# A change to a kernel

A Trainium2 kernel in raw Bass. Each change is traced through the code before it is run; then its result is given, and at the end why.

## The inputs

From the reference program:

~~~python
kernel_name = 'mk_seq_postln_d1_jaxref_r8_1f2560'
_drawn_inputs = setup_inputs
def setup_inputs(seed: int=0):
    np.random.seed(seed)
    _w = jnp.asarray
    def _L0_attn_setup():
        import jax, jax.numpy as jnp
        import numpy as np
        import math
        NUM_HEADS = 16
        key = jax.random.key(seed)
        ks = jax.random.split(key, 5)
        B, S, D = (2, 256, 256)
        scale = 1.0 / math.sqrt(D)
        return {'x': jax.random.normal(ks[0], (B, S, D), dtype=jnp.float32), 'Wq': jax.random.normal(ks[1], (D, D), dtype=jnp.float32) * scale, 'Wk': jax.random.normal(ks[2], (D, D), dtype=jnp.float32) * scale, 'Wv': jax.random.normal(ks[3], (D, D), dtype=jnp.float32) * scale, 'Wp': jax.random.normal(ks[4], (D, D), dtype=jnp.float32) * scale}
    _L0_attn_in = _L0_attn_setup()
    def _L0_ffn_setup():
        import jax, jax.numpy as jnp
        import numpy as np
        H, I, E, K = (256, 96, 8, 2)
        NUM_LOADED = 8
        key = jax.random.key(seed)
        ks = jax.random.split(key, 5)
        scale = 0.02
        return {'hidden_states': jax.random.normal(ks[0], (2, 128, H), dtype=jnp.float32), 'router_w': jax.random.normal(ks[1], (E, H), dtype=jnp.float32) * scale, 'gate_w': jax.random.normal(ks[2], (E, I, H), dtype=jnp.float32) * scale, 'up_w': jax.random.normal(ks[3], (E, I, H), dtype=jnp.float32) * scale, 'down_w': jax.random.normal(ks[4], (E, H, I), dtype=jnp.float32) * scale}
    _L0_ffn_in = _L0_ffn_setup()
    _d = {'L0_attn_x': _L0_attn_in['x'], 'L0_attn_Wq': _L0_attn_in['Wq'], 'L0_attn_Wk': _L0_attn_in['Wk'], 'L0_attn_Wv': _L0_attn_in['Wv'], 'L0_attn_Wp': _L0_attn_in['Wp'], 'L0_ffn_router_w': _L0_ffn_in['router_w'], 'L0_ffn_gate_w': _L0_ffn_in['gate_w'], 'L0_ffn_up_w': _L0_ffn_in['up_w'], 'L0_ffn_down_w': _L0_ffn_in['down_w']}
    _x0 = _d['L0_attn_x']
    _d['L0_attn_x'] = jax.random.normal(jax.random.fold_in(jax.random.key(seed), 1), (2, 512, 256), dtype=_x0.dtype)
    del _x0
    return _d
def setup_inputs(seed=0):
    import zlib
    import numpy as np
    out = dict(_drawn_inputs(seed))
    spreads = {}
    factors = {'L0_ffn_router_w': 8.0,
     'L0_ffn_gate_w': 7.777,
     'L0_ffn_up_w': 7.713,
     'L0_ffn_down_w': 7.692}
    for name, (base, spread) in spreads.items():
        noise = np.random.default_rng([zlib.crc32(name.encode()), seed]).standard_normal(out[name].shape)
        drawn = base * np.exp(spread * noise) if base else spread * noise
        out[name] = jnp.asarray(drawn.astype(out[name].dtype))
    for name, factor in factors.items():
        out[name] = (out[name] * factor).astype(out[name].dtype)
    return out
~~~

## The kernel

This version passes the check below. Parts that the changes do not touch are left out, as marked.

~~~python
from contextlib import ExitStack
import concourse.bass as bass
from concourse import mybir
F32 = mybir.dt.float32
F32R = mybir.dt.float32r
BF16 = mybir.dt.bfloat16
U32 = mybir.dt.uint32
ALU = mybir.AluOpType
ACT = mybir.ActivationFunctionType
AX = mybir.AxisListType
P = 128
B, S, D = 2, 512, 256
H, HD = 16, 16
KC = D // P
NT = S // P
QH = 4
NQ = H // QH
G = B * NQ
E, I = 8, 96
EI = E * I
FC = EI // P
EPS = 1e-5
SCALE = HD ** -0.5
MASKED = -1e30
PARTS = ((0, 1, 0), (2, 2, 3))
MAXROW = 96
SLOT = [0, 1, 2, 3, 0, 1, 2, 0]
SLOTS = 4
FILLS = [SLOT[:g + 1].count(SLOT[g]) for g in range(G)]
SEG = [0, 512, 896, 1152]
PTW = 1280
VW = 32
UNITS1 = [(3, [h]) for h in range(4)] + [(2, [h]) for h in range(4)] + [(1, [0, 1]), (1, [2, 3]), (0, [0, 1, 2, 3])]
UNITS2 = [(3 - t, hs) for t, hs in UNITS1]
NU = len(UNITS1)
MASK_MADE = 2
IDENT_MADE = 4
SLOT_MADE = [0, 6, 8, 10]
CONSTS = 12
WARM = 8
CONSTS_ALL = CONSTS + E + 7
MASK_AFTER = [4, 8, 10, 11]
LEAD = NU + 7
def chain(b):
    return [("OTR", b, 0), ("OTR", b, 1), ("Y", b, 0), ("Y", b, 1), ("LN1", b, 0), ("XT", b, 0), ("XT", b, 1),
            ("RL", b, 0), ("RT", b, 0), ("RC", b, 0)]
def make_plan():
    plan = [("PROJ", 0, n) for n in range(4)] + [("V", 0, 0)]
    projections = {2: ("V", 0, 1), 5: ("PROJ", 1, 0), 9: ("PROJ", 1, 1), 14: ("PROJ", 1, 2),
                   LEAD + 4: ("PROJ", 1, 3), LEAD + 12: ("V", 1, 0), LEAD + 16: ("V", 1, 1)}
    links = dict(zip([(5, 2), (5, 4), (5, 6), (5, 8), (6, 0), (6, 2), (6, 4), (6, 6), (6, 8), (7, 1)], chain(0)))
    experts = {(7, 4): ("GU", 0, 0)}
    for s in range(G * NU + LEAD):
        if s < G * NU:
            plan.append(("S1", s // NU, s % NU))
        if s in projections:
            plan.append(projections[s])
        if NU < s < (G + 1) * NU and s % NU in (1, 2):
            plan.append(("NM" if s % NU == 1 else "NL", s // NU - 1, 0))
        if s >= LEAD:
            g, u = divmod(s - LEAD, NU)
            plan.append(("S2", g, u))
            if g >= 1 and u in (2, 4, 6, 8):
                plan.append(("PV", g - 1, u // 2 - 1))
            if g >= 1 and u == 9:
                plan.append(("OC", g - 1, 0))
            if g >= 2 and u == 1:
                plan.append(("OT", g - 2, 0))
            if (g, u) in links:
                plan.append(links[g, u])
            if (g, u) in experts:
                plan.append(experts[g, u])
            if g in (3, 4, 5) and u in (1, 3, 5, 7):
                plan.append(("GH", 0, 4 * (g - 3) + u // 2))
            if g == 6 and u < FC:
                plan.append(("WH", 0, u))
    plan += [("SG", 0, 0), ("GU", 0, 1), ("SG", 0, 1), ("OT", G - 2, 0)] + [("PV", G - 1, j) for j in range(NT)]
    plan += [("OC", G - 1, 0), ("GU", 0, 2), ("SG", 0, 2)]
    links = [("OT", G - 1, 0)] + chain(1)
    n_links = {3: (1, 2), 4: (1, 1), 5: (1, 2), 6: (1, 0), 7: (1, 0), 8: (1, 0)}
    for n in range(3, B * FC + 3):
        back = ((n - 3) // FC, (n - 3) % FC)
        plan += [("CB", *back), ("HL", *back)]
        if n < B * FC:
            plan += [("GU", n // FC, n % FC), ("SG", n // FC, n % FC)]
        before, after = n_links.get(n, (0, 0))
        plan += [links.pop(0) for _ in range(before)]
        plan.append(("DN", *back))
        plan += [links.pop(0) for _ in range(after)]
        if back[1] == FC - 1:
            plan.append(("LN2", back[0], 0))
    assert not links
    return plan
PLAN = make_plan()
EARLY = {s: n for n, s in enumerate([s for s in PLAN[:PLAN.index(("S2", 0, 0))] if s[0] in ("PROJ", "V")])}
LATE = [s for s in PLAN if s[0] in ("PROJ", "V") and s not in EARLY]
EARLY_QK = sum(s[0] == "PROJ" for s in EARLY)
EARLY_V = len(EARLY) - EARLY_QK
MISC = {s: n for n, s in enumerate([s for s in PLAN if s in LATE or s[0] in ("NM", "OT", "OTR", "Y", "XT", "RL", "RT", "RC")])}
def layer_kernel(nc, xT_d, x_d, wqkv_d, wp_d, wr_d, wgu_d, wd_d, out_d):
    with ExitStack() as ctx:
        def sb(name, shape, dt=F32):
            return ctx.enter_context(nc.sbuf_tensor(name, shape, dt))
        def sem(name):
            return ctx.enter_context(nc.semaphore(name))
# ... lines 106 to 108 left out
        gu_raw = early[:, 0:KC * 2 * EI].rearrange("p (k n) -> p k n", k=KC)
        wp = sb("wp", [P, KC, D])
        wd_raw = sb("wd_raw", [P, FC, D])
# ... lines 112 to 115 left out
        gu_hi = qk[0][:, 0:3].rearrange("p a k n -> p (a k n)").rearrange("p (k n) -> p k n", k=KC)
        gu_lo = qk[1][:, 0:3].rearrange("p a k n -> p (a k n)").rearrange("p (k n) -> p k n", k=KC)
# ... lines 118 to 124 left out
        wd_hl = flat[1][:, 0:2 * FC * D].rearrange("p (a c n) -> p a c n", a=2, c=FC)
# ... lines 126 to 137 left out
        stats = sb("stats", [P, 2 * B * NT, 6])
        mv = sb("mv", [P, 2 * B * NT, 2])
        var_eps = sb("var_eps", [P, 2 * B * NT])
        rstd = sb("rstd", [P, 2 * B * NT])
# ... lines 142 to 144 left out
        top = sb("top", [P, NT, E])
        topi = sb("topi", [P, NT, E], U32)
        topf = sb("topf", [P, NT, 2])
        gap = sb("gap", [P, NT])
        th = sb("th", [P, NT])
        wsel = sb("wsel", [P, NT, 2])
        c1 = sb("c1", [P, NT, E])
        coef = sb("coef", [P, NT, E])
# ... lines 153 to 156 left out
        spread = attnT[0:2 * E].rearrange("p k n -> p (k n)")[:, 0:EI]
        spread_r = sb("spread_r", [2 * E, EI], F32R)
        iota_e = sb("iota_e", [P, E])
        minus_half = sb("minus_half", [P, 2])
        bank = [ctx.enter_context(nc.psum_tensor(f"bank{n}", [P, 512], F32)) for n in range(8)]
        s1_bank, s2_bank, pv_bank, misc = bank[0:3], [bank[3], bank[4], bank[6]], bank[5], bank[7]
        proj_bank = bank[3:6]
        ffn_bank, coef_bank, y_bank = bank[0:3], bank[6], bank[3:5]
        def gate_bank(n):
            return ffn_bank[2 * n % 3]
        def up_bank(n):
            return ffn_bank[(2 * n + 1) % 3]
        ld_xT = [sem(n) for n in ("ld_xT0_k0", "ld_xT0_k1", "ld_xT1")]
        ld_wp, ld_x, ld_wr, ld_gu, ld_wd = (sem(n) for n in ("ld_wp", "ld_x", "ld_wr", "ld_gu", "ld_wd"))
        ld_w = [sem(f"ld_w{n}") for n in "qkv"]
        consts = sem("consts")
# ... lines 173 to 191 left out
        m_read = sem("m_read")
# ... lines 193 to 195 left out
        stat_done = sem("stat_done")
        rstd_done = sem("rstd_done")
# ... lines 198 to 205 left out
        gu_hi_done = sem("gu_hi_done")
        gu_split = sem("gu_split")
        wd_hi_done = sem("wd_hi_done")
        wd_split = sem("wd_split")
# ... lines 210 to 220 left out
        def projected(eng, step):
            if step in EARLY:
                eng.wait_ge(proj, EARLY[step] + 1)
                return proj_bank[EARLY[step] % 3]
            eng.wait_ge(m_full, MISC[step] + 1)
            return misc
        block = ctx.enter_context(nc.Block())
        @block.sync
        def _(sp):
            for k in range(KC):
                sp.dma_start(xT[:, k, 0:S], xT_d[:, k, 0:S]).then_inc(ld_xT[k], 16)
            sp.dma_start(wqkv[:, 2], wqkv_d[:, 2]).then_inc(ld_w[2], 16)
            sp.dma_start(xT[:, :, S:2 * S], xT_d[:, :, S:2 * S]).then_inc(ld_xT[KC], 16)
            def fill(g):
                b, c, r = g // NQ, g % NQ // 2, 64 * (g % 2)
                if FILLS[g] > 1:
                    sp.wait_ge(s2, NU * (max(n for n in range(g) if SLOT[n] == SLOT[g]) + 1))
                elif g == 0:
                    sp.wait_ge(slot0_set, 3)
                else:
                    sp.wait_ge(consts, SLOT_MADE[g])
                for part in range(4):
                    sp.wait_ge(qk_lo if part % 2 else qk_hi, 4 * b + 2 * c + part // 2 + 1)
                    for n in range(3):
                        if PARTS[part // 2][n] == part:
                            sp.dma_start(stack[SLOT[g]][HD * n:HD * n + HD, part // 2, :, :].bitcast(F32),
                                         qk[b][r:r + 64, part, c, :].bitcast(F32)).then_inc(filled[SLOT[g]], 16)
            fill(0)
            fill(1)
            fill(2)
            fill(3)
            sp.dma_start(x[:, :, :], x_d).then_inc(ld_x, 16)
            sp.dma_start(wp[:, :, :], wp_d).then_inc(ld_wp, 16)
            sp.dma_start(wr_raw[:, :, :], wr_d).then_inc(ld_wr, 16)
            sp.dma_start(wd_raw[:, :, :], wd_d).then_inc(ld_wd, 16)
            for step, g, u in PLAN:
                if step in ("NM", "NL"):
                    n = 0 if step == "NM" else 1
                    sp.wait_ge((nm_hi, nm_lo)[n], g + 1)
                    sp.dma_start(stack[SLOT[g]][MAXROW + n:MAXROW + n + 1, 1, :, :].bitcast(F32),
                                 nm[n][:, :].bitcast(F32)).then_inc(nm_in[n], 16)
                    if step == "NL" and g == 2:
                        sp.wait_ge(m_full, MISC[LATE[-1]] + 1)
                        sp.dma_start(gu_raw, wgu_d).then_inc(ld_gu, 16)
                if step == "S2" and u == NU - 1:
                    for n in [n for n in range(g + 1, G) if SLOT[n] == SLOT[g]][0:1]:
                        fill(n)
                if step == "LN2":
                    for t in range(g * NT, g * NT + NT, 2):
                        sp.wait_ge(ln_done, (B * NT + t) // 2 + 1)
                        sp.dma_start(out_d[:, t:t + 2, :], x[:, t:t + 2, :]).then_inc(stored, 16)
            sp.wait_ge(stored, 16 * B * NT // 2)
        @block.gpsimd
        def _(pool):
            made = 0
            def make(ins):
                nonlocal made
                made += 1
                ins.then_inc(consts, 1)
                pool.wait_ge(consts, made)
# ... lines 281 to 303 left out
            make(nc.gpsimd.tensor_copy(spread_r[:, :], spread[:, :]))
            pool.wait_ge(ld_wr, 16)
            make(nc.gpsimd.tensor_copy(wr[:, :, 0:E], wr_raw[:, :, :]))
            make(nc.gpsimd.tensor_tensor(wr[:, :, E:2 * E], wr_raw[:, :, :], wr[:, :, 0:E].bitcast(F32), ALU.subtract))
            assert made == CONSTS_ALL
            own = 0
            def then(ins):
                nonlocal own
                own += 1
                ins.then_inc(pool_own, 1)
                pool.wait_ge(pool_own, own)
            for step, g, u in PLAN:
                if step == "S2" and u + 1 in MASK_AFTER:
                    j = MASK_AFTER.index(u + 1)
                    pool.wait_ge(exp_done, NU * g + u + 1)
                    v = pt[:, g % 2, :, SEG[j]:SEG[j] + P]
                    nc.gpsimd.affine_select(out=v, in_=v, compare_op=ALU.is_ge, fill=0.0, base=0,
                                            pattern=[[0, QH], [1, P]], channel_multiplier=-1).then_inc(masked, 1)
                    if g == 5 and j == 0:
                        for n in range(SLOTS):
                            pool.wait_ge(filled[n], 96 * SLOT.count(n))
                    for n in range(2 * j, 2 * j + 2) if g == 5 else range(8 + j, 9 + j) if g == 6 else ():
                        k, cols = n // 6, slice(n % 6 * 256, n % 6 * 256 + 256)
                        pool.wait_ge(gu_hi_done, n + 1)
                        nc.gpsimd.tensor_tensor(gu_lo[:, k, cols], gu_raw[:, k, cols], gu_hi[:, k, cols].bitcast(F32),
                                                ALU.subtract).then_inc(gu_split, 1)
                    for c in range(2 * j, 2 * j + 2) if g == G - 1 and j < FC // 2 else ():
                        pool.wait_ge(wd_hi_done, c + 1)
                        nc.gpsimd.tensor_tensor(wd_hl[:, 1, c, :], wd_raw[:, c, :], wd_hl[:, 0, c, :].bitcast(F32),
                                                ALU.subtract).then_inc(wd_split, 1)
                if step == "LN1" or step == "LN2":
                    first = NT * g if step == "LN1" else NT * (B + g)
                    for n in range(first, first + NT, 2):
                        pool.wait_ge(stat_done, n + 2)
                        then(nc.gpsimd.tensor_scalar(var_eps[:, n:n + 2], mv[:, n:n + 2, 1], EPS, None, ALU.add))
                        nc.gpsimd.tensor_tensor(rstd[:, n:n + 2], var_eps[:, n:n + 2], minus_half[:, :],
                                                ALU.pow).then_inc(rstd_done, 1)
        @block.scalar
        def _(act):
            act.dma_start(wqkv[:, 1], wqkv_d[:, 1]).then_inc(ld_w[1], 16)
            act.dma_start(wqkv[:, 0], wqkv_d[:, 0]).then_inc(ld_w[0], 16)
            for step, g, u in PLAN:
                if step == "PROJ":
                    src = projected(act, (step, g, u))
                    nc.scalar.copy(qk[g][:, 2 * (u % 2), u // 2, :], src[:, :]).then_inc(qk_hi, 1)
                elif step == "V":
                    src = projected(act, (step, g, u))
                    t = g * NT + 2 * u
                    nc.scalar.copy(vv[:, t:t + 2, :, 0:HD],
                                   src[:, :].rearrange("p (t h d) -> p t h d", t=2, h=H)).then_inc(v_done, 1)
                    if (step, g, u) in LATE:
                        act.wait_ge(v_done, 2 * g + u + 1)
                        act.sem_inc(m_read, 1)
                elif step == "GH":
                    if u == 0:
                        act.wait_ge(ld_gu, 16)
                        for n in range(SLOTS):
                            act.wait_ge(filled[n], 96 * SLOT[:NQ].count(n))
                    k, cols = u // 6, slice(u % 6 * 256, u % 6 * 256 + 256)
                    nc.scalar.copy(gu_hi[:, k, cols], gu_raw[:, k, cols]).then_inc(gu_hi_done, 1)
                elif step == "WH":
                    if u == 0:
                        act.wait_ge(ld_wd, 16)
                        act.wait_ge(s2, NU * 6)
                    nc.scalar.copy(wd_hl[:, 0, u, :], wd_raw[:, u, :]).then_inc(wd_hi_done, 1)
                elif step == "NM":
                    act.wait_ge(m_full, MISC[step, g, u] + 1)
                    if g >= 1:
                        act.wait_ge(nm_in[0], 16 * g)
                        act.wait_ge(nm_lo, g)
                    nc.scalar.mul(nm[0][:, :], misc[0:QH * NT, 0:P], -1.0).then_inc(nm_hi, 1)
                elif step == "S2":
                    j, heads = UNITS2[u]
                    w = S - P * j
                    n = NU * g + u
                    act.wait_ge(s2, n + 1)
                    if g >= 2 and u == 0:
                        act.wait_ge(pv, NT * (g - 1))
# ... lines 382 to 384 left out
                elif step == "OC":
                    act.wait_ge(pv, NT * (g + 1))
                    if g >= 2:
                        act.wait_ge(m_full, MISC["OT", g - 2, 0] + 1)
                    nc.scalar.copy(ot[:, g % 2, :], pv_bank[:, :]).then_inc(ot_copied, 1)
                elif step == "OTR":
                    act.wait_ge(m_full, MISC[step, g, u] + 1)
                    if g == 0 and u == 0:
                        act.wait_ge(consts, CONSTS_ALL)
                    nc.scalar.copy(attnT[:, u, :], misc[:, :]).then_inc(m_read, 1)
                elif step == "XT":
                    act.wait_ge(m_full, MISC[step, g, u] + 1)
                    nc.scalar.copy(x1T[:, 0, g, u, :], misc[:, :]).then_inc(x1T_hi, 1)
                elif step == "RL":
                    act.wait_ge(m_full, MISC[step, g, u] + 1)
                    nc.scalar.copy(lgT[:, :], misc[0:2 * E, :]).then_inc(m_read, 1)
                elif step == "RT":
                    act.wait_ge(gap_done, g + 1)
                    nc.scalar.activation(th[:, :], gap[:, :], ACT.Tanh, scale=0.5).then_inc(th_done, 1)
                elif step == "SG":
                    n = FC * g + u
                    act.wait_ge(gate, n + 1)
                    if n == 0:
                        act.wait_ge(gu_split, KC * 6)
                    if n >= 2:
                        act.wait_ge(gated_done, n - 1)
                    nc.scalar.activation(silu_g[:, n % 2, :], gate_bank(n)[:, :], ACT.Silu).then_inc(silu_done, 1)
                elif step == "CB":
                    n = FC * g + u
                    act.wait_ge(hid, n + 1)
                    if n >= 3:
                        act.wait_ge(down, 2 * (n - 2))
                    nc.scalar.copy(h_hl[:, n % 3, 0, :], hidden[:, n % 2, :]).then_inc(hid_hi, 1)
        @block.vector
        def _(dve):
            own = 0
            def then(ins):
                nonlocal own
                own += 1
                ins.then_inc(dve_own, 1)
                dve.wait_ge(dve_own, own)
            def norm_stats(n):
                then(nc.vector.bn_stats(stats[:, n, :], x[:, n % (B * NT), :]))
                nc.vector.bn_aggr(mv[:, n, :], stats[:, n, :]).then_inc(stat_done, 1)
            def norm_apply(n):
                dve.wait_ge(rstd_done, n // 2 + 1)
                for i in range(n, n + 2):
                    t = i % (B * NT)
                    last = nc.vector.tensor_scalar(x[:, t, :], x[:, t, :], mv[:, i, 0:1], rstd[:, i:i + 1],
                                                   ALU.subtract, ALU.mult)
                last.then_inc(ln_done, 1)
            nc.vector.memset(warm[:, :], 0.0).then_inc(warm_set, 1)
            for side in range(2):
                nc.vector.memset(stack[0][0:MAXROW, side].bitcast(F32), 0.0).then_inc(slot0_set, 1)
            nc.vector.memset(stack[0][MAXROW:MAXROW + 2, 0].bitcast(F32), 1.0).then_inc(slot0_set, 1)
            for step, g, u in PLAN:
                if step == "PROJ":
                    side = 2 * (u % 2)
                    src = projected(dve, (step, g, u))
                    dve.wait_ge(qk_hi, 4 * g + u + 1)
                    nc.vector.tensor_tensor(qk[g][:, side + 1, u // 2, :], src[:, :],
                                            qk[g][:, side, u // 2, :].bitcast(F32), ALU.subtract).then_inc(qk_lo, 1)
                    if (step, g, u) in LATE:
                        dve.wait_ge(qk_lo, 4 * g + u + 1)
                        dve.sem_inc(m_read, 1)
                elif step == "S1":
# ... lines 451 to 454 left out
                    if n == 0:
                        dve.wait_ge(consts, MASK_MADE)
                    for m, h in enumerate(heads):
                        scores = s1_bank[n % 3][:, m * w:m * w + w]
                        last = nc.vector.tensor_tensor_reduce(scores, scores, mask[:, S - w:S], 1.0, MASKED, ALU.add,
                                                              ALU.max, mx[:, g % 2, h, t:t + 1])
                    last.then_inc(s1_read, 1)
                elif step == "NL":
                    dve.wait_ge(nm_hi, g + 1)
                    if g >= 1:
                        dve.wait_ge(nm_in[1], 16 * g)
                    nc.vector.scalar_tensor_tensor(out=nm[1][:, :], in0=misc[0:QH * NT, 0:P], scalar=-1.0,
                                                   in1=nm[0][:, :].bitcast(F32), op0=ALU.mult,
                                                   op1=ALU.subtract).then_inc(nm_lo, 1)
                    dve.wait_ge(nm_lo, g + 1)
                    dve.sem_inc(m_read, 1)
                elif step == "OT":
                    m = misc[:, :].rearrange("p (t h c) -> p t h c", t=NT, h=QH)
                    dve.wait_ge(m_full, MISC[step, g, u] + 1)
                    if g == NQ:
                        dve.wait_ge(m_full, MISC["OTR", 0, 1] + 1)
                    then(nc.vector.reciprocal(rden[:, g % 2], m[:, :, :, HD]))
                    q = g % NQ
                    o = attn[:, :, q * 64:q * 64 + 64].rearrange("p t (h d) -> p t h d", h=QH)
                    nc.vector.tensor_tensor(o, m[:, :, :, 0:HD], rden[:, g % 2].unsqueeze(3).to_broadcast([P, NT, QH, HD]),
                                            ALU.mult).then_inc(attn_done, 1)
                    dve.wait_ge(attn_done, g + 1)
                    dve.sem_inc(m_read, 1)
                elif step == "Y":
                    dve.wait_ge(m_full, MISC[step, g, u] + 1)
                    if g == 0 and u == 0:
                        dve.wait_ge(ld_x, 16)
                    t = g * NT + 2 * u
                    own_x = x[:, t:t + 2, :].rearrange("p t n -> p (t n)")
                    nc.vector.tensor_tensor(own_x, misc[:, :], own_x, ALU.add).then_inc(m_read, 1)
                    dve.wait_ge(m_read, MISC[step, g, u] + 1)
                    norm_stats(t)
                    norm_stats(t + 1)
                elif step == "LN1":
                    norm_apply(NT * g)
                    norm_apply(NT * g + 2)
                elif step == "LN2":
                    for m in range(2):
                        dve.wait_ge(down, 2 * (FC * g + FC - 1) + m + 1)
                        t = g * NT + 2 * m
                        own_x = x[:, t:t + 2, :].rearrange("p t n -> p (t n)")
                        nc.vector.tensor_tensor(own_x, y_bank[m][:, :], own_x, ALU.add).then_inc(y_read, 1)
                        dve.wait_ge(y_read, 2 * g + m + 1)
                        norm_stats(B * NT + t)
                        norm_stats(B * NT + t + 1)
                    norm_apply(NT * (B + g))
                    norm_apply(NT * (B + g) + 2)
                elif step == "XT":
                    dve.wait_ge(x1T_hi, KC * g + u + 1)
                    nc.vector.tensor_tensor(x1T[:, 1, g, u, :], misc[:, :], x1T[:, 0, g, u, :].bitcast(F32),
                                            ALU.subtract).then_inc(x1T_done, 1)
                    dve.wait_ge(x1T_done, KC * g + u + 1)
                    dve.sem_inc(m_read, 1)
                elif step == "RT":
                    m = misc[:, 0:NT * 2 * E].rearrange("p (t n) -> p t n", t=NT)
                    dve.wait_ge(m_full, MISC[step, g, u] + 1)
                    then(nc.vector.tensor_copy(lg2[:, :, :], m[:, :, E:2 * E]))
                    nc.vector.tensor_tensor(lg[:, :, :], m[:, :, 0:E], lg2[:, :, :], ALU.add).then_inc(m_read, 1)
                    dve.wait_ge(m_read, MISC[step, g, u] + 1)
                    for t in range(NT):
                        last = nc.vector.max(top[:, t, :], lg[:, t, :])
# ... lines 521 to 523 left out
                    then(last)
                    then(nc.vector.tensor_copy(topf[:, :, :], topi[:, :, 0:2]))
                    nc.vector.tensor_tensor(gap[:, :], top[:, :, 0], top[:, :, 1], ALU.subtract).then_inc(gap_done, 1)
                    dve.wait_ge(th_done, g + 1)
                    nc.vector.tensor_scalar(wsel[:, :, 0], th[:, :], 0.5, 0.5, ALU.mult, ALU.add)
                    then(nc.vector.tensor_scalar(wsel[:, :, 1], th[:, :], -0.5, 0.5, ALU.mult, ALU.add))
                    if g == 0:
                        dve.wait_ge(consts, CONSTS_ALL)
                    for t in range(NT):
                        nc.vector.tensor_scalar(c1[:, t, :], iota_e[:, :], topf[:, t, 0:1], wsel[:, t, 0:1],
                                                ALU.is_equal, ALU.mult)
                        last = nc.vector.tensor_scalar(coef[:, t, :], iota_e[:, :], topf[:, t, 1:2], wsel[:, t, 1:2],
                                                       ALU.is_equal, ALU.mult)
                    then(last)
                    then(nc.vector.tensor_tensor(coef[:, :, :], coef[:, :, :], c1[:, :, :], ALU.add))
                    then(nc.vector.tensor_copy(coefhl[:, :, 0:E].bitcast(F32R), coef[:, :, :]))
                    nc.vector.tensor_tensor(coefhl[:, :, E:2 * E], coef[:, :, :], coefhl[:, :, 0:E],
                                            ALU.subtract).then_inc(coef_done, 1)
                elif step == "RC":
                    dve.wait_ge(m_full, MISC[step, g, u] + 1)
                    nc.vector.tensor_copy(coefT[:, g, :], misc[0:2 * E, :]).then_inc(coefT_done, 1)
                    dve.wait_ge(coefT_done, g + 1)
                    dve.sem_inc(m_read, 1)
                elif step == "SG":
# ... lines 548 to 552 left out
                    nc.vector.tensor_tensor(gated[:, n % 3, :], up_bank(n)[:, :], silu_g[:, n % 2, :],
                                            ALU.mult).then_inc(gated_done, 1)
                elif step == "CB":
                    n = FC * g + u
                    dve.wait_ge(coefs, n + 1)
                    dve.wait_ge(gated_done, n + 1)
                    nc.vector.tensor_tensor(hidden[:, n % 2, :], coef_bank[:, :], gated[:, n % 3, :],
                                            ALU.mult).then_inc(hid, 1)
                elif step == "HL":
                    n = FC * g + u
                    dve.wait_ge(hid_hi, n + 1)
                    nc.vector.tensor_tensor(h_hl[:, n % 3, 1, :], hidden[:, n % 2, :], h_hl[:, n % 3, 0, :].bitcast(F32),
                                            ALU.subtract).then_inc(hid_lo, 1)
        @block.tensor
        def _(pe):
            def misc_free(step):
                if MISC[step] >= 1:
                    pe.wait_ge(m_read, MISC[step])
            pe.wait_ge(warm_set, 1)
            for _ in range(WARM):
                nc.tensor.matmul(s1_bank[0][:, :], warm[:, 0:P], warm[:, :], start=True, stop=True)
            for step, g, u in PLAN:
                if step in ("PROJ", "V"):
                    if g == 0 and (step == "PROJ" and u < 2 or step == "V" and u == 0):
                        pe.wait_ge(ld_w[1 - u % 2 if step == "PROJ" else 2], 16)
                    if step == "PROJ" and g == 1 and u == 0:
                        pe.wait_ge(ld_xT[KC], 16)
                    if (step, g, u) in EARLY:
# ... lines 581 to 583 left out
                        if before and before[0][0] == "PROJ":
                            pe.wait_ge(qk_lo, 4 * before[0][1] + before[0][2] + 1)
                        elif before:
                            pe.wait_ge(v_done, 2 * before[0][1] + before[0][2] + 1)
                    else:
                        dst = misc
# ... lines 590 to 665 left out
                    last.then_inc(m_full, 1)
                elif step == "Y":
                    misc_free((step, g, u))
                    pe.wait_ge(ld_wp, 16)
                    for m in range(2):
                        t = 2 * u + m
                        for k in range(KC):
# ... lines 673 to 681 left out
                elif step == "RL":
                    misc_free((step, g, u))
                    pe.wait_ge(x1T_done, KC * (g + 1))
                    pe.wait_ge(consts, CONSTS_ALL)
                    for k in range(KC):
                        for part in (1, 0):
                            last = nc.tensor.matmul(misc[0:2 * E, :], wr[:, k, :], x1T[:, part, g, k, :],
                                                    start=(k == 0 and part == 1), stop=(k == KC - 1 and part == 0))
                    last.then_inc(m_full, 1)
                elif step == "RT":
                    misc_free((step, g, u))
                    for t in range(NT):
                        last = nc.tensor.transpose(misc[:, t * 2 * E:t * 2 * E + 2 * E], lgT[:, t * P:t * P + P],
                                                   ident[0:2 * E, 0:2 * E])
                    last.then_inc(m_full, 1)
# ... lines 697 to 702 left out
                elif step == "GU":
                    n = FC * g + u
                    if n == 0:
                        pe.wait_ge(gu_split, KC * 6)
                        pe.wait_ge(s1_read, NU * G)
                    if u == 0:
                        pe.wait_ge(x1T_done, KC * (g + 1))
# ... lines 710 to 746 left out
def kernel(L0_attn_x, L0_attn_Wq, L0_attn_Wk, L0_attn_Wv, L0_attn_Wp, L0_ffn_router_w, L0_ffn_gate_w, L0_ffn_up_w, L0_ffn_down_w):
# ... lines 748 to 750 left out
    def rows(a):
        return np.ascontiguousarray(a.reshape(-1, P, a.shape[1]).transpose(1, 0, 2))
    def by_group(w):
        return w.T.reshape(D, NQ, QH, HD).transpose(0, 1, 3, 2).reshape(D, D)
# ... lines 755 to 765 left out
    aps = [nc.dram_tensor(n + "_dram", a.shape, mybir.dt.from_np(a.dtype), kind="ExternalInput").ap() for n, a in arrays.items()]
    out = nc.dram_tensor("out_dram", [P, B * NT, D], F32, kind="ExternalOutput").ap()
# ... lines 768 to 771 left out
~~~

## The check

Each version is built for the chip and then run in the instruction-level simulator with its race detector on. The run must end, and the outputs must be finite and agree with the reference within bounds. A version can fail by a data race, a semaphore race, a deadlock, NaN or inf, wrong values, a read of memory that it has not written, or a refusal by the build. The simulator fills memory that was never written with NaN and refuses most reads of bytes that still belong to an earlier tile.

## Change 1, to the kernel above

~~~diff
--- before.py
+++ after.py
@@ -40,23 +40,25 @@
 WARM = 8
 CONSTS_ALL = CONSTS + E + 7
 MASK_AFTER = [4, 8, 10, 11]
-LEAD = NU + 7
+PIECES = KC * 2 * EI // D
+LEAD = NU + 8
 def chain(b):
-    return [("OTR", b, 0), ("OTR", b, 1), ("Y", b, 0), ("Y", b, 1), ("LN1", b, 0), ("XT", b, 0), ("XT", b, 1),
-            ("RL", b, 0), ("RT", b, 0), ("RC", b, 0)]
+    return [("OTR", b, 0), ("OTR", b, 1), ("Y", b, 0), ("Y", b, 1), ("RS", b, 0), ("LN1", b, 0), ("XT", b, 0), ("XT", b, 1),
+            ("RL", b, 0), ("RT", b, 0), ("RW", b, 0), ("RC", b, 0)]
 def make_plan():
-    plan = [("PROJ", 0, n) for n in range(4)] + [("V", 0, 0)]
-    projections = {2: ("V", 0, 1), 5: ("PROJ", 1, 0), 9: ("PROJ", 1, 1), 14: ("PROJ", 1, 2),
-                   LEAD + 4: ("PROJ", 1, 3), LEAD + 12: ("V", 1, 0), LEAD + 16: ("V", 1, 1)}
-    links = dict(zip([(5, 2), (5, 4), (5, 6), (5, 8), (6, 0), (6, 2), (6, 4), (6, 6), (6, 8), (7, 1)], chain(0)))
-    experts = {(7, 4): ("GU", 0, 0)}
+    plan = [(step, 0, n) for n in range(4) for step in ("PROJ", "PL")] + [("V", 0, 0)]
+    projections = {2: ("V", 0, 1), 5: ("PROJ", 1, 0), 7: ("PL", 1, 0), 9: ("PROJ", 1, 1), 11: ("PL", 1, 1),
+                   14: ("PROJ", 1, 2), 16: ("PL", 1, 2), LEAD + 2: ("PROJ", 1, 3), LEAD + 4: ("PL", 1, 3),
+                   LEAD + 10: ("V", 1, 0), LEAD + 14: ("V", 1, 1)}
+    links = dict(zip([(5, 2), (5, 4), (5, 6), (5, 7), (5, 8), (6, 0), (6, 3), (6, 6), (6, 8), (6, 10), (7, 1), (7, 3)], chain(0)))
+    split_from, first_expert = (5, 8), (7, 2)
     for s in range(G * NU + LEAD):
         if s < G * NU:
             plan.append(("S1", s // NU, s % NU))
         if s in projections:
             plan.append(projections[s])
-        if NU < s < (G + 1) * NU and s % NU in (1, 2):
-            plan.append(("NM" if s % NU == 1 else "NL", s // NU - 1, 0))
+        if NU < s < (G + 1) * NU and s % NU in (2, 3):
+            plan.append(("NM" if s % NU == 2 else "NL", s // NU - 1, 0))
         if s >= LEAD:
             g, u = divmod(s - LEAD, NU)
             plan.append(("S2", g, u))
@@ -68,27 +70,34 @@
                 plan.append(("OT", g - 2, 0))
             if (g, u) in links:
                 plan.append(links[g, u])
-            if (g, u) in experts:
-                plan.append(experts[g, u])
+            if (g, u) == first_expert:
+                plan.append(("GU", 0, 0))
             if g in (3, 4, 5) and u in (1, 3, 5, 7):
                 plan.append(("GH", 0, 4 * (g - 3) + u // 2))
+            if 0 <= s - LEAD - NU * split_from[0] - split_from[1] < PIECES:
+                plan.append(("GL", 0, s - LEAD - NU * split_from[0] - split_from[1]))
             if g == 6 and u < FC:
                 plan.append(("WH", 0, u))
-    plan += [("SG", 0, 0), ("GU", 0, 1), ("SG", 0, 1), ("OT", G - 2, 0)] + [("PV", G - 1, j) for j in range(NT)]
-    plan += [("OC", G - 1, 0), ("GU", 0, 2), ("SG", 0, 2)]
-    links = [("OT", G - 1, 0)] + chain(1)
-    n_links = {3: (1, 2), 4: (1, 1), 5: (1, 2), 6: (1, 0), 7: (1, 0), 8: (1, 0)}
+    plan += [("SG", 0, 0), ("PV", G - 1, 0), ("PV", G - 1, 1), ("GU", 0, 1), ("SG", 0, 1), ("PV", G - 1, 2), ("PV", G - 1, 3)]
+    plan += [("OC", G - 1, 0), ("OT", G - 2, 0)] + [("WL", 0, c) for c in range(FC)]
+    plan += [("CB", 0, 0), ("HL", 0, 0), ("GU", 0, 2), ("SG", 0, 2), ("OT", G - 1, 0)]
+    links = chain(1)
+    n_links = {3: (1, 1, 1), 4: (1, 2, 0), 5: (0, 2, 0), 6: (0, 1, 1), 7: (0, 1, 1)}
     for n in range(3, B * FC + 3):
-        back = ((n - 3) // FC, (n - 3) % FC)
-        plan += [("CB", *back), ("HL", *back)]
+        before, middle, after = n_links.get(n, (0, 0, 0))
+        for m in range(n - 2, min(n - 1, B * FC)):
+            plan += [("CB", m // FC, m % FC), ("HL", m // FC, m % FC)]
+        plan += [links.pop(0) for _ in range(before)]
         if n < B * FC:
             plan += [("GU", n // FC, n % FC), ("SG", n // FC, n % FC)]
-        before, after = n_links.get(n, (0, 0))
-        plan += [links.pop(0) for _ in range(before)]
+        plan += [links.pop(0) for _ in range(middle)]
+        back = ((n - 3) // FC, (n - 3) % FC)
         plan.append(("DN", *back))
         plan += [links.pop(0) for _ in range(after)]
         if back[1] == FC - 1:
-            plan.append(("LN2", back[0], 0))
+            plan.append(("YS", back[0], 0))
+        if n - 4 in (FC - 1, B * FC - 2):
+            plan.append(("LN2", (n - 4) // FC, 0))
     assert not links
     return plan
 PLAN = make_plan()
@@ -145,6 +154,7 @@
         top = sb("top", [P, NT, E])
         topi = sb("topi", [P, NT, E], U32)
         topf = sb("topf", [P, NT, 2])
+        is_best = sb("is_best", [P, 2, NT, E])
         gap = sb("gap", [P, NT])
         th = sb("th", [P, NT])
         wsel = sb("wsel", [P, NT, 2])
@@ -157,11 +167,13 @@
         spread = attnT[0:2 * E].rearrange("p k n -> p (k n)")[:, 0:EI]
         spread_r = sb("spread_r", [2 * E, EI], F32R)
         iota_e = sb("iota_e", [P, E])
-        minus_half = sb("minus_half", [P, 2])
+        minus_half = sb("minus_half", [P, NT])
         bank = [ctx.enter_context(nc.psum_tensor(f"bank{n}", [P, 512], F32)) for n in range(8)]
-        s1_bank, s2_bank, pv_bank, misc = bank[0:3], [bank[3], bank[4], bank[6]], bank[5], bank[7]
+        s1_bank, s2_bank, pv_bank = bank[0:3], [bank[3], bank[4], bank[6]], bank[5]
         proj_bank = bank[3:6]
         ffn_bank, coef_bank, y_bank = bank[0:3], bank[6], bank[3:5]
+        def misc_bank(step):
+            return bank[5] if step in chain(1) and (MISC[step] - MISC["OTR", 1, 0]) % 2 else bank[7]
         def gate_bank(n):
             return ffn_bank[2 * n % 3]
         def up_bank(n):
@@ -223,7 +235,7 @@
                 eng.wait_ge(proj, EARLY[step] + 1)
                 return proj_bank[EARLY[step] % 3]
             eng.wait_ge(m_full, MISC[step] + 1)
-            return misc
+            return misc_bank(step)
         block = ctx.enter_context(nc.Block())
         @block.sync
         def _(sp):
@@ -319,30 +331,33 @@
                     v = pt[:, g % 2, :, SEG[j]:SEG[j] + P]
                     nc.gpsimd.affine_select(out=v, in_=v, compare_op=ALU.is_ge, fill=0.0, base=0,
                                             pattern=[[0, QH], [1, P]], channel_multiplier=-1).then_inc(masked, 1)
-                    if g == 5 and j == 0:
+                if step == "GL":
+                    if u == 0:
                         for n in range(SLOTS):
                             pool.wait_ge(filled[n], 96 * SLOT.count(n))
-                    for n in range(2 * j, 2 * j + 2) if g == 5 else range(8 + j, 9 + j) if g == 6 else ():
-                        k, cols = n // 6, slice(n % 6 * 256, n % 6 * 256 + 256)
-                        pool.wait_ge(gu_hi_done, n + 1)
-                        nc.gpsimd.tensor_tensor(gu_lo[:, k, cols], gu_raw[:, k, cols], gu_hi[:, k, cols].bitcast(F32),
-                                                ALU.subtract).then_inc(gu_split, 1)
-                    for c in range(2 * j, 2 * j + 2) if g == G - 1 and j < FC // 2 else ():
-                        pool.wait_ge(wd_hi_done, c + 1)
-                        nc.gpsimd.tensor_tensor(wd_hl[:, 1, c, :], wd_raw[:, c, :], wd_hl[:, 0, c, :].bitcast(F32),
-                                                ALU.subtract).then_inc(wd_split, 1)
-                if step == "LN1" or step == "LN2":
-                    first = NT * g if step == "LN1" else NT * (B + g)
-                    for n in range(first, first + NT, 2):
-                        pool.wait_ge(stat_done, n + 2)
-                        then(nc.gpsimd.tensor_scalar(var_eps[:, n:n + 2], mv[:, n:n + 2, 1], EPS, None, ALU.add))
-                        nc.gpsimd.tensor_tensor(rstd[:, n:n + 2], var_eps[:, n:n + 2], minus_half[:, :],
-                                                ALU.pow).then_inc(rstd_done, 1)
+                    k, cols = u // 6, slice(u % 6 * D, u % 6 * D + D)
+                    pool.wait_ge(gu_hi_done, u + 1)
+                    nc.gpsimd.tensor_tensor(gu_lo[:, k, cols], gu_raw[:, k, cols], gu_hi[:, k, cols].bitcast(F32),
+                                            ALU.subtract).then_inc(gu_split, 1)
+                if step == "WL":
+                    pool.wait_ge(wd_hi_done, u + 1)
+                    nc.gpsimd.tensor_tensor(wd_hl[:, 1, u, :], wd_raw[:, u, :], wd_hl[:, 0, u, :].bitcast(F32),
+                                            ALU.subtract).then_inc(wd_split, 1)
+                if step == "RS" or step == "YS":
+                    first = NT * g if step == "RS" else NT * (B + g)
+                    step_n = NT if step == "RS" else 2
+                    for n in range(first, first + NT, step_n):
+                        m = n + step_n
+                        pool.wait_ge(stat_done, m)
+                        then(nc.gpsimd.tensor_scalar(var_eps[:, n:m], mv[:, n:m, 1], EPS, None, ALU.add))
+                        nc.gpsimd.tensor_tensor(rstd[:, n:m], var_eps[:, n:m], minus_half[:, 0:step_n],
+                                                ALU.pow).then_inc(rstd_done, step_n // 2)
         @block.scalar
         def _(act):
             act.dma_start(wqkv[:, 1], wqkv_d[:, 1]).then_inc(ld_w[1], 16)
             act.dma_start(wqkv[:, 0], wqkv_d[:, 0]).then_inc(ld_w[0], 16)
             for step, g, u in PLAN:
+                misc = misc_bank((step, g, u)) if (step, g, u) in MISC else None
                 if step == "PROJ":
                     src = projected(act, (step, g, u))
                     nc.scalar.copy(qk[g][:, 2 * (u % 2), u // 2, :], src[:, :]).then_inc(qk_hi, 1)
@@ -359,7 +374,7 @@
                         act.wait_ge(ld_gu, 16)
                         for n in range(SLOTS):
                             act.wait_ge(filled[n], 96 * SLOT[:NQ].count(n))
-                    k, cols = u // 6, slice(u % 6 * 256, u % 6 * 256 + 256)
+                    k, cols = u // 6, slice(u % 6 * D, u % 6 * D + D)
                     nc.scalar.copy(gu_hi[:, k, cols], gu_raw[:, k, cols]).then_inc(gu_hi_done, 1)
                 elif step == "WH":
                     if u == 0:
@@ -398,14 +413,14 @@
                 elif step == "RL":
                     act.wait_ge(m_full, MISC[step, g, u] + 1)
                     nc.scalar.copy(lgT[:, :], misc[0:2 * E, :]).then_inc(m_read, 1)
-                elif step == "RT":
+                elif step == "RW":
                     act.wait_ge(gap_done, g + 1)
                     nc.scalar.activation(th[:, :], gap[:, :], ACT.Tanh, scale=0.5).then_inc(th_done, 1)
                 elif step == "SG":
                     n = FC * g + u
                     act.wait_ge(gate, n + 1)
                     if n == 0:
-                        act.wait_ge(gu_split, KC * 6)
+                        act.wait_ge(gu_split, PIECES)
                     if n >= 2:
                         act.wait_ge(gated_done, n - 1)
                     nc.scalar.activation(silu_g[:, n % 2, :], gate_bank(n)[:, :], ACT.Silu).then_inc(silu_done, 1)
@@ -424,8 +439,12 @@
                 ins.then_inc(dve_own, 1)
                 dve.wait_ge(dve_own, own)
             def norm_stats(n):
-                then(nc.vector.bn_stats(stats[:, n, :], x[:, n % (B * NT), :]))
-                nc.vector.bn_aggr(mv[:, n, :], stats[:, n, :]).then_inc(stat_done, 1)
+                for i in range(n, n + 2):
+                    last = nc.vector.bn_stats(stats[:, i, :], x[:, i % (B * NT), :])
+                then(last)
+                for i in range(n, n + 2):
+                    last = nc.vector.bn_aggr(mv[:, i, :], stats[:, i, :])
+                last.then_inc(stat_done, 2)
             def norm_apply(n):
                 dve.wait_ge(rstd_done, n // 2 + 1)
                 for i in range(n, n + 2):
@@ -438,13 +457,14 @@
                 nc.vector.memset(stack[0][0:MAXROW, side].bitcast(F32), 0.0).then_inc(slot0_set, 1)
             nc.vector.memset(stack[0][MAXROW:MAXROW + 2, 0].bitcast(F32), 1.0).then_inc(slot0_set, 1)
             for step, g, u in PLAN:
-                if step == "PROJ":
+                misc = misc_bank((step, g, u)) if (step, g, u) in MISC else None
+                if step == "PL":
                     side = 2 * (u % 2)
-                    src = projected(dve, (step, g, u))
+                    src = projected(dve, ("PROJ", g, u))
                     dve.wait_ge(qk_hi, 4 * g + u + 1)
                     nc.vector.tensor_tensor(qk[g][:, side + 1, u // 2, :], src[:, :],
                                             qk[g][:, side, u // 2, :].bitcast(F32), ALU.subtract).then_inc(qk_lo, 1)
-                    if (step, g, u) in LATE:
+                    if ("PROJ", g, u) in LATE:
                         dve.wait_ge(qk_lo, 4 * g + u + 1)
                         dve.sem_inc(m_read, 1)
                 elif step == "S1":
@@ -460,6 +480,7 @@
                                                               ALU.max, mx[:, g % 2, h, t:t + 1])
                     last.then_inc(s1_read, 1)
                 elif step == "NL":
+                    misc = misc_bank(("NM", g, u))
                     dve.wait_ge(nm_hi, g + 1)
                     if g >= 1:
                         dve.wait_ge(nm_in[1], 16 * g)
@@ -489,11 +510,10 @@
                     nc.vector.tensor_tensor(own_x, misc[:, :], own_x, ALU.add).then_inc(m_read, 1)
                     dve.wait_ge(m_read, MISC[step, g, u] + 1)
                     norm_stats(t)
-                    norm_stats(t + 1)
                 elif step == "LN1":
                     norm_apply(NT * g)
                     norm_apply(NT * g + 2)
-                elif step == "LN2":
+                elif step == "YS":
                     for m in range(2):
                         dve.wait_ge(down, 2 * (FC * g + FC - 1) + m + 1)
                         t = g * NT + 2 * m
@@ -501,7 +521,7 @@
                         nc.vector.tensor_tensor(own_x, y_bank[m][:, :], own_x, ALU.add).then_inc(y_read, 1)
                         dve.wait_ge(y_read, 2 * g + m + 1)
                         norm_stats(B * NT + t)
-                        norm_stats(B * NT + t + 1)
+                elif step == "LN2":
                     norm_apply(NT * (B + g))
                     norm_apply(NT * (B + g) + 2)
                 elif step == "XT":
@@ -524,16 +544,19 @@
                     then(last)
                     then(nc.vector.tensor_copy(topf[:, :, :], topi[:, :, 0:2]))
                     nc.vector.tensor_tensor(gap[:, :], top[:, :, 0], top[:, :, 1], ALU.subtract).then_inc(gap_done, 1)
+                    if g == 0:
+                        dve.wait_ge(consts, CONSTS_ALL)
+                    for n in range(2):
+                        last = nc.vector.tensor_tensor(is_best[:, n], iota_e[:, :].unsqueeze(1).to_broadcast([P, NT, E]),
+                                                       topf[:, :, n:n + 1].to_broadcast([P, NT, E]), ALU.is_equal)
+                    then(last)
+                elif step == "RW":
                     dve.wait_ge(th_done, g + 1)
                     nc.vector.tensor_scalar(wsel[:, :, 0], th[:, :], 0.5, 0.5, ALU.mult, ALU.add)
                     then(nc.vector.tensor_scalar(wsel[:, :, 1], th[:, :], -0.5, 0.5, ALU.mult, ALU.add))
-                    if g == 0:
-                        dve.wait_ge(consts, CONSTS_ALL)
-                    for t in range(NT):
-                        nc.vector.tensor_scalar(c1[:, t, :], iota_e[:, :], topf[:, t, 0:1], wsel[:, t, 0:1],
-                                                ALU.is_equal, ALU.mult)
-                        last = nc.vector.tensor_scalar(coef[:, t, :], iota_e[:, :], topf[:, t, 1:2], wsel[:, t, 1:2],
-                                                       ALU.is_equal, ALU.mult)
+                    for n, c in ((0, c1), (1, coef)):
+                        last = nc.vector.tensor_tensor(c[:, :, :], is_best[:, n], wsel[:, :, n:n + 1].to_broadcast([P, NT, E]),
+                                                       ALU.mult)
                     then(last)
                     then(nc.vector.tensor_tensor(coef[:, :, :], coef[:, :, :], c1[:, :, :], ALU.add))
                     then(nc.vector.tensor_copy(coefhl[:, :, 0:E].bitcast(F32R), coef[:, :, :]))
@@ -566,12 +589,15 @@
         @block.tensor
         def _(pe):
             def misc_free(step):
-                if MISC[step] >= 1:
+                if step in chain(1) and step != ("OTR", 1, 0):
+                    pe.wait_ge(m_read, MISC[step] - 1)
+                elif MISC[step] >= 1:
                     pe.wait_ge(m_read, MISC[step])
             pe.wait_ge(warm_set, 1)
             for _ in range(WARM):
                 nc.tensor.matmul(s1_bank[0][:, :], warm[:, 0:P], warm[:, :], start=True, stop=True)
             for step, g, u in PLAN:
+                misc = misc_bank((step, g, u)) if (step, g, u) in MISC else None
                 if step in ("PROJ", "V"):
                     if g == 0 and (step == "PROJ" and u < 2 or step == "V" and u == 0):
                         pe.wait_ge(ld_w[1 - u % 2 if step == "PROJ" else 2], 16)
@@ -666,6 +692,7 @@
                     last.then_inc(m_full, 1)
                 elif step == "Y":
                     misc_free((step, g, u))
+                    pe.wait_ge(m_read, MISC["OTR", g, 1] + 1)
                     pe.wait_ge(ld_wp, 16)
                     for m in range(2):
                         t = 2 * u + m
@@ -690,6 +717,7 @@
                     last.then_inc(m_full, 1)
                 elif step == "RT":
                     misc_free((step, g, u))
+                    pe.wait_ge(m_read, MISC["RL", g, 0] + 1)
                     for t in range(NT):
                         last = nc.tensor.transpose(misc[:, t * 2 * E:t * 2 * E + 2 * E], lgT[:, t * P:t * P + P],
                                                    ident[0:2 * E, 0:2 * E])
@@ -703,7 +731,7 @@
                 elif step == "GU":
                     n = FC * g + u
                     if n == 0:
-                        pe.wait_ge(gu_split, KC * 6)
+                        pe.wait_ge(gu_split, PIECES)
                         pe.wait_ge(s1_read, NU * G)
                     if u == 0:
                         pe.wait_ge(x1T_done, KC * (g + 1))
~~~

### Trace

1. The diff in order.
- Constants: `PIECES = KC*2*EI//D` = 2·1536/256 = 12; `LEAD` goes from 18 to 19; `chain` gains RS and RW.
- Plan: PL is split from PROJ; NM/NL move to s%11 = 2, 3; GL, WL and YS are new; CB/HL run one expert chunk earlier; the tail is reordered.
- Buffers: `is_best` [P,2,4,8] is new, and `minus_half` becomes [P,4].
- `misc_bank`: chain(1) steps alternate bank 7 / bank 5.
- Pool: GL, WL, and RS/YS with four columns or two, using `gu_split`, `wd_split`, `rstd_done`.
- Scalar: a local `misc`; Tanh at RW.
- Vector: PL, paired `norm_stats`, YS/LN2 split, `is_best` products.
- Tensor: a looser `misc_free` for chain(1), plus two explicit `m_read` waits.

2. Does the new plan consume every link? `chain` has 12 entries, and the batch-0 dictionary has 12 keys, from (5,2) to (7,3). For batch 1, `n_links` takes 3+3+2+2+2 = 12. The assert holds. n=3: OTR0, OTR1, Y0. n=4: Y1, RS, LN1. n=5: XT0, XT1. n=6: RL, RT. n=7: RW, RC.

3. PROJ/PL. Early steps are P00..P03, V00, V01, P10, P11, P12, nine in all, with the last PL at s=16 before S2(0,0) at s=19. PE's reuse wait, `pe.wait_ge(qk_lo, ...)`, looks three steps back; for P03 that is PL(0,0), placed right after PROJ 0. Late: PROJ(1,3) at 21 and PL at 23, then NM(1) at 24. No other MISC step lies between, so `m_read` is raised by PL before PE needs it. `projected(dve, ("PROJ", g, u))` looks up the right key.

4. NM/NL timing. NM(g) is at s = 11(g+1)+2, NL one later, S2(g,0) at 11(g+1)+8. NM(7) is at 90, below 99. In S2 coordinates they are u=5 and u=6; OT is at u=1 and no link sits at u=5. At (5,6) NL precedes Y0 in the plan. No cycle appears. `misc_bank(("NM", g, u))` returns bank 7.

5. Fills. fill(7) follows S2(4,10) at s=73, and S1(7,0) is at 77. fill(7) waits `s2` ≥ 55, which PE reaches at 73, so no cycle is formed. The S1 operand lines are left out.

6. GL. It starts at s = 19+55+8 = 82 and ends at 93, which is (6,8). It writes `gu_lo`, which is `qk[1]`; the waits are `filled[n]` ≥ 96·SLOT.count(n), i.e. all 48 fill DMAs, and `gu_hi_done` ≥ u+1. Each fill issues 6 DMAs = 96. These are the former waits, at other places. GU(0,0) at (7,2) waits 12 = PIECES, after GL in every stream.

7. WL/DN. WL(c) waits `wd_hi_done` c+1, and WH runs in group 6. All six WL precede DN(0,0) in the plan, so `wd_split` reaches 6.

8. Statistics. `norm_stats(t)` issues two bn_stats, waits for the later one, then issues two bn_aggr and adds 2. VectorE is strict FIFO, per the Trainium skill's TensorE page, and `then(last)` supplies the read-after-write wait its VectorE page demands. Counts: Y00→2, Y01→4; RS(0) waits 4. Y10, Y11→8; RS(1) waits 8. YS(0), at n=8, gives 10 and 12 and Pool waits exactly those; YS(1) gives 14 and 16. `rstd_done`: 2, 4, then 5..8. `norm_apply(4)` waits 3, `norm_apply(8)` waits 5, `norm_apply(14)` waits 8. LN2(0) is at n=9 and LN2(1) at n=14 after YS(1); the stores wait `ln_done` 5 upward. All agree.

9. `minus_half[:, 0:4]`: its memset is left out. `var_eps[:, n:m]` and `mv[:, n:m, 1]` are both [P,4].

10. Router. `is_best[:, n]`, the iota broadcast and the `topf` broadcast are [P,4,8]; `then(tensor_copy(topf...))` precedes them, and `consts` is awaited before iota is read. `then(last)` closes `is_best` before RW. `wsel[:, :, 1]` is waited on, and `[:, :, 0]` was issued before it. `th` is rewritten only after `gap_done` 2, which the vector stream raises after using `th`. The product is the same selection.

11. Experts. CB(m) is at n = m+2. `hidden[n % 2]`: HL(n-2) waited for `hid_hi` before CB(n) on VectorE. `h_hl[n % 3]`: ACT waits `down` 2(n-2), from DN(n-3), placed two iterations earlier. `gated[n % 3]`: VectorE's SG(n) waits `hid` n-2, raised by CB(n-3), before it overwrites. CB(0) needs `gated_done` 1, from the earlier SG(0). It still follows PV(7), as bank 6 requires. Its PE waits are left out.

12. Bank 5. Chain(1) indices: OTR0 7, OTR1 5, Y0 7, Y1 5, XT0 7, XT1 5, RL 7, RT 5, RC 7. Bank 5 last held PV(7), read by OC(7). OTR(1,1) follows OT(7), whose transposes need `ot` from OC(7); that PE wait line is left out. `y_bank` is banks 3 and 4, and the coefficients use 6: no overlap.

13. Loosened waits, with M = MISC of OTR(1,0). OTR0 waits M, OTR1 waits M. Y0 waits M+1, then `MISC["OTR", g, 1] + 1` = M+2, so `attnT` is complete. Y1 waits M+2, covering OTR1 in bank 5. XT0 waits M+3 (Y0 read), XT1 M+4 (Y1), RL M+5 (XT0), RT M+6 then M+7, RC M+7 (RL read). Each bank's previous reader has finished, and `lgT` is complete for RT.

14. Can another increment meet one of these counts? OTR0/OTR1 are both read on ScalarE, and Y0, Y1, XT0, XT1 are all counted from VectorE, which waits `m_read` after each Y, so they stay in order. Y0 cannot overlap OTR1 because of the M+2 wait.

15. The open pair is XT1 (VectorE `dve.sem_inc(m_read, 1)`) and RL (ScalarE copy). RL on PE waits only M+5 and `x1T_done`, and `x1T_done` rises before the sem_inc. Could RL's increment meet RT's wait of M+6 while XT1's is missing? In the plan XT1 is in n=5, and n=6 begins with CB(4). ScalarE executes CB(4) before RL, with `act.wait_ge(hid, n + 1)` = 5. That `hid` increment comes from VectorE's CB(4), after the sem_inc in VectorE's stream. So XT1's `m_read` increment precedes ScalarE's RL increment, and the wait has one meaning.

16. VectorE's own waits: Y1 waits M+4 while XT has not been issued there; RT waits M+8 before RC. Both are exact.

17. Names. Each compute body sets `misc` per step, `None` outside MISC. `dst = misc` on PE serves the late projections with bank 7. New SBUF is 256 B plus 8 B a partition.

18. Forecast: the build should succeed and the run should end with matching values. The riskiest new access is the reuse of the two banks with `m_read` counted one step behind; the line closing its hardest case is `act.wait_ge(hid, n + 1)` in CB(4), with the explicit RL wait before RT. What remains is in the left-out lines: the OT wait on `ot_copied`, the PE waits of CB, and the `minus_half` fill.

Verdict before the run: it passes the check (chance of passing: 82 in 100).

### Result

The version passed the check.

## Why change 1 passed

A near version failed with a semaphore race:

~~~text
SemaphoreRace: Activation (I-723) increments semaphore 135:m_read from 34 to 35 and is not ordered after PE (I-2411)'s wait for it >= 34, which can be met by DVE (I-1251) (incremented it to 34) and also by this update: on hardware the wait may pass after either.
~~~

From that version to this one (the hunks that bear on the fault; 10 others are left out):

~~~diff
--- before.py
+++ after.py
@@ -78,10 +79,9 @@
             if g == 6 and u < FC:
                 plan.append(("WH", 0, u))
-            if g == 7 and u in range(1, FC + 1):
-                plan.append(("WL", 0, u - 1))
-    plan += [("SG", 0, 0), ("OT", G - 2, 0), ("GU", 0, 1), ("SG", 0, 1)] + [("PV", G - 1, j) for j in range(NT)]
-    plan += [("OC", G - 1, 0), ("CB", 0, 0), ("HL", 0, 0), ("GU", 0, 2), ("SG", 0, 2), ("OT", G - 1, 0)]
+    plan += [("SG", 0, 0), ("PV", G - 1, 0), ("PV", G - 1, 1), ("GU", 0, 1), ("SG", 0, 1), ("PV", G - 1, 2), ("PV", G - 1, 3)]
+    plan += [("OC", G - 1, 0), ("OT", G - 2, 0)] + [("WL", 0, c) for c in range(FC)]
+    plan += [("CB", 0, 0), ("HL", 0, 0), ("GU", 0, 2), ("SG", 0, 2), ("OT", G - 1, 0)]
     links = chain(1)
-    n_links = {3: (1, 1, 1), 4: (1, 2, 0), 5: (1, 1, 1), 6: (0, 1, 1), 7: (0, 1, 0)}
+    n_links = {3: (1, 1, 1), 4: (1, 2, 0), 5: (0, 2, 0), 6: (0, 1, 1), 7: (0, 1, 1)}
     for n in range(3, B * FC + 3):
         before, middle, after = n_links.get(n, (0, 0, 0))
~~~

The fragile place is `misc_free`, which for chain(1) waits one count behind. `("OTR", 1, 0)` has MISC 28, so RT is 35 and its first wait is `m_read` >= 34. XT1's reader on VectorE raises 33 to 34 and RL's reader on ScalarE raises 34 to 35. RL on PE waits for 33 and `x1T_done`, which rises before XT1's `dve.sem_inc(m_read, 1)`, so neither puts RL's increment after XT1's.

In the near version, `5: (1, 1, 1)` puts XT1 in the middle and RL right after `DN`, with no ScalarE wait on VectorE between them. The message fits: DVE makes 34, Activation makes 35, and PE's wait for 34 can be met by either. That this wait is RT's is likely, from the counts.

Here `5: (0, 2, 0)` and `6: (0, 1, 1)` move RL past CB(4). ScalarE's CB(4) runs `act.wait_ge(hid, n + 1)`, that is 5, and VectorE issues CB(4) after XT1's sem_inc. The rule, from the message, is that a wait's count must not be reachable through a different increment that is ordered neither after the wait nor after the increments the wait counted.

PE's next wait, `MISC["RL", g, 0] + 1` = 35, needs both increments, so the near fault probably harms nothing on a chip; not run.

The trace in hindsight. The forecast was right, and step 15 decided it: it found the XT1/RL pair and the CB(4) wait that orders it. Step 11 is false in "It still follows PV(7), as bank 6 requires": `pv_bank` is `bank[5]`; bank 6 is the third `s2_bank` and then `coef_bank`. Step 15's "waits only M+5 and `x1T_done`" omits RL's `pe.wait_ge(consts, CONSTS_ALL)`. Step 17's "Each compute body sets `misc` per step" holds for scalar, vector and tensor, but the Pool body has none. Steps 5, 9, 11 and 12 rested on left-out lines: the S1 operands, the `minus_half` fill, PE's CB waits and OT's wait. The pass settles these for the simulator.

To carry over. When waits on a semaphore shared by several engines are loosened by one count, check for each wait whether the next increment comes from another engine, and what orders it after the earlier one or after the wait itself. Moving one step in the plan can remove that order.
